# A change to a kernel

A Trainium2 kernel in raw Bass. Each change is traced through the code before it is run; then its result is given, and at the end why.

## The inputs

From the reference program:

~~~python
kernel_name = 'mk_cond_resid_d2_seqx_r4_969e3c'
~~~

The reference program's inputs, by name, type and shape:

~~~text
x: float32 [2, 1024, 256]
fside_Bx8_0: float32 [2, 8]
condB_sharedgateprob: float32 [2]
itok_B_0_2: int32 [2]
L0_cond_Wg: float32 [8, 256, 1024]
L0_cond_Wu: float32 [8, 256, 1024]
L0_cond_Wd: float32 [8, 1024, 256]
L0_cond_Sg: float32 [256, 1024]
L0_cond_Su: float32 [256, 1024]
L0_cond_Sd: float32 [1024, 256]
L1_cond_W1: float32 [256, 64]
L1_cond_b1: float32 [64]
L1_cond_v: float32 [64]
~~~

## The kernel

This version passes the check below. Parts that the changes do not touch are left out, as marked.

~~~python
import itertools
from contextlib import ExitStack
from math import prod
import concourse.bass as bass
from concourse import mybir
F32 = mybir.dt.float32
F32R = mybir.dt.float32r
I32 = mybir.dt.int32
ALU = mybir.AluOpType
ACT = mybir.ActivationFunctionType
AX_X = mybir.AxisListType.X
P = 128
# ... lines 13 to 16 left out
NP = 7
def cond_resid_kernel(nc, x, fside, shared_gate, prompt_type, Wg, Wu, Wd, Sg, Su, Sd, W1, b1, v, out):
    B, S, D = x.shape
    E, _, F = Wg.shape
    A = W1.shape[1]
    KD = D // P
    NT = S // BANK
# ... lines 24 to 26 left out
    PAIR = 2
    LAG = 2
    HB = LAG + 1
    WR = 3
    DR = 3
    DN = 8
    RAWS = 2
# ... lines 34 to 42 left out
    NU = len(uses)
# ... lines 44 to 50 left out
    round_at = {n - WR: n for n in range(WR, NU)}
    x_dram = x.rearrange("b (h j p) d -> b h p j d", p=P, j=PIECE)
    out_dram = out.rearrange("b (h j p) d -> b h p j d", p=P, j=PIECE)
    with ExitStack() as ctx:
# ... lines 55 to 86 left out
        w0_parts = place("w0_parts", [P, 2, NP - 2, P], F32R, l1_at[1])
# ... lines 88 to 95 left out
        raw = place("raw", [P, RAWS, 8, PAIR * P], F32, work_at)
# ... lines 97 to 134 left out
        zero = sb("zero", [P, 1])
        warm = sb("warm", [P, 1])
        ident = sb("ident", [P, P])
        before = sb("before", [P, P])
        after = sb("after", [P, P])
# ... lines 140 to 211 left out
        wq_kept = nc.dram_tensor("wq_kept", [NU, P, 2, NP, P], F32, kind="Internal").ap()
# ... lines 213 to 216 left out
        e_ps = bank("e_ps")
        v_both = banks("v_both", 2)
# ... lines 219 to 230 left out
        xT_done = sem("xT_done")
        xT_copied = sem("xT_copied")
        xT_own = sem("xT_own")
        s_done = [sem(f"s_done{b}") for b in range(B)]
        w0_stored = sem("w0_stored")
        xs_hi_done = [sem(f"xs_hi_done{b}") for b in range(B)]
        xs_split = [sem(f"xs_split{b}") for b in range(B)]
        staged_g = [sem(f"staged_g{s}") for s in range(RAWS)]
        staged_u = [sem(f"staged_u{s}") for s in range(RAWS)]
# ... lines 240 to 246 left out
        t_step = sem("t_step")
        gu0_hi_done = sem("gu0_hi_done")
        gu0_split = sem("gu0_split")
        gu1_hi_done = sem("gu1_hi_done")
        gu1_split = sem("gu1_split")
        gu_hi_done = sem("gu_hi_done")
        gu_split = sem("gu_split")
# ... lines 254 to 258 left out
        p_done = {q: sem(f"p{q}_done") for q in range(1, NP + 1)}
        seeded = sem("seeded")
# ... lines 261 to 359 left out
        def weights(i):
            return wq[:, i % WR, 0], wq[:, i % WR, 1]
# ... lines 362 to 365 left out
        UP0 = [w[:, 0:2, :] for w in weights(2)]
# ... lines 367 to 370 left out
        LAST = [[g_ps[:], v_ps[0]], [acc[0][1], e_ps[:]]]
        ATT = [[e_ps[:]], [acc[1][1][:, 0:BANK // 2], acc[1][0][:, 0:BANK // 2]]]
# ... lines 373 to 383 left out
            return c_hi[q][p % len(c_hi[q])][:], c_lo[q][p % len(c_lo[q])][:]
        CONST_STEPS = 6 + 6 + 12 + 4 + 6 + 6 + 2 + B * (6 + 6 + 3)
        SQ = {5: 0, 7: 1, 6: 2, 3: 3}
        X1_AT = 20
# ... lines 388 to 393 stand in the diff
            return s_tmp[SQ[q]][:]
        def x_source(b, q):
            if q in SQ:
                return sum_of(b, q)
# ... lines 398 to 402 left out
        def load_w(queue, m, w, tiles, rows, sem):
            e, f = uses[m * PAIR]
            n = len(tiles)
            s, at, cols = m % RAWS, tiles[0] * P, slice((f + tiles[0]) * P, (f + tiles[0] + n) * P)
            queue.dma_start(raw[:, s, rows, at:at + n * P],
                            w[e % E][:, cols].rearrange("(k p) f -> p k f", p=P)).then_inc(sem, 16)
        def load_gu(queue, m):
            g, u = (Wg, Wu) if uses[m * PAIR][0] < E else ([Sg], [Su])
            load_w(queue, m, g, range(PAIR), slice(1, 3), staged_g[m % RAWS])
            load_w(queue, m, u, range(PAIR), slice(0, 4, 3), staged_u[m % RAWS])
        MOVES = list(itertools.product(range(KD), range(P // CUT), range(P // CUT)))
        def move_x1(queue, b, n):
            k, a, c = MOVES[n]
            cols = slice(k * P + a * CUT, k * P + (a + 1) * CUT)
# ... lines 417 to 425 left out
        def load_x_cut(queue, k, a):
            rows = slice(a * CUT, (a + 1) * CUT)
# ... lines 428 to 430 left out
        def _(sp):
# ... lines 432 to 434 left out
            load_w(sp, 0, Wg, (1,), slice(1, 3), staged_g[0])
            load_w(sp, 0, Wu, (1,), slice(0, 4, 3), staged_u[0])
            for i in range(NJ // PIECE):
                sp.wait_ge(x_loaded[i], 16)
            load_gu(sp, 1)
            sp.dma_start(probs[:], fside.unsqueeze(0).broadcast_to([P, B, E])).then_inc(gates_loaded, 16)
            sp.dma_start(sg[:], shared_gate.unsqueeze(0).broadcast_to([P, B])).then_inc(gates_loaded, 16)
            load_d(sp, 0)
            load_d(sp, 1)
            sp.dma_start(ptype_i[:], prompt_type.unsqueeze(0).broadcast_to([P, B])).then_inc(l1_loaded, 16)
            sp.dma_start(W1_sb[:], W1.rearrange("(k p) a -> p k a", p=P)).then_inc(l1_loaded, 16)
            for t in range(NT):
                sp.dma_start(b1_sb[t * A:(t + 1) * A, :], b1.unsqueeze(1)).then_inc(l1_loaded, 16)
                sp.dma_start(v_sb[t * A:(t + 1) * A, t:t + 1], v.unsqueeze(1)).then_inc(l1_loaded, 16)
# ... lines 449 to 453 left out
            for n in range(NU):
                m = n // PAIR + RAWS
                if n == 0:
                    sp.wait_ge(gu0_split, 1)
# ... lines 458 to 470 stand in the diff
                        load_x_cut(sp, k, n - 4)
                if n % PAIR == 0 and n // PAIR >= KEEP:
                    keep_d(n // PAIR - KEEP)
            def fetch_d(p):
# ... lines 475 to 482 left out
            for n in range(NU):
# ... lines 484 to 489 left out
                if n == 0:
                    sp.wait_ge(w0_stored, 16)
                sp.dma_start(wq[:, i % WR].bitcast(F32), wq_kept[n]).then_inc(wq_fetched[i % WR], 16)
# ... lines 493 to 508 left out
        def _(pool):
# ... lines 510 to 515 left out
            def t_made(ins):
                t_steps[0] += 1
                ins.then_inc(t_step, 1)
                pool.wait_ge(t_step, t_steps[0])
            nc.gpsimd.memset(zero[:], 0.0).then_inc(ones_ready, 1)
# ... lines 521 to 524 left out
            def split(src, hi, lo, n, hi_done, hi_count, lo_done):
                nc.gpsimd.tensor_tensor(hi, src, zero[:, 0:1].unsqueeze(2).broadcast_to([P, n, P]),
                                        ALU.add).then_inc(hi_done, 1)
                pool.wait_ge(hi_done, hi_count)
                nc.gpsimd.tensor_tensor(lo, src, hi.bitcast(F32), ALU.subtract).then_inc(lo_done, 1)
            def combine(s, cols):
                w = raw[:, s, :, cols]
                n = cols.stop - cols.start
                t_made(nc.gpsimd.tensor_tensor(w[:, 4:6, :], w[:, 1:4:2, :],
                                               w[:, 0:1, :].broadcast_to([P, 2, n]), ALU.subtract))
                t_made(nc.gpsimd.tensor_tensor(w[:, 6, :], w[:, 3, :], w[:, 4, :], ALU.add))
                t_made(nc.gpsimd.tensor_tensor(w[:, 7, :], w[:, 2, :], w[:, 6, :], ALU.subtract))
            def split_d(n):
                if n == 0:
                    pool.wait_ge(staged_d[0], 16)
                own = slice(n * KD, (n + 1) * KD)
                hi, lo = wd[:, 0, 0, own, :], wd[:, 0, 1, own, :]
                nc.gpsimd.tensor_tensor(hi, raw_d[0][:, own, :], zero[:, 0:1].unsqueeze(2).broadcast_to([P, KD, P]),
                                        ALU.add).then_inc(d_hi_done, 1)
                pool.wait_ge(d_hi_done, n + 1)
                nc.gpsimd.tensor_tensor(lo, raw_d[0][:, own, :], hi.bitcast(F32), ALU.subtract).then_inc(d_split, 1)
            def rest_d(k):
                own = slice(0, PAIR * KD)
                pool.wait_ge(d_hi_done, PAIR + k)
                nc.gpsimd.tensor_tensor(wd[:, k % DR, 1, own, :], raw_d[k % RAWD][:, own, :],
                                        wd[:, k % DR, 0, own, :].bitcast(F32), ALU.subtract).then_inc(d_split, PAIR)
            td_steps = [0]
            def sums_d(k):
# ... lines 553 to 557 left out
                td_made(nc.gpsimd.tensor_tensor(w[:, 4:6, :], w[:, 1:4:2, :], w[:, 0:2, :], ALU.subtract))
                td_made(nc.gpsimd.tensor_tensor(w[:, 6, :], w[:, 3, :], w[:, 4, :], ALU.subtract))
                td_made(nc.gpsimd.tensor_tensor(w[:, 7, :], w[:, 2, :], w[:, 6, :], ALU.subtract))
            def rest_td(k):
                pool.wait_ge(td_hi_done, k + 1)
# ... lines 563 to 583 stand in the diff
                                                  pattern=[[sign, P]], channel_multiplier=-sign))
                const(nc.gpsimd.iota(lane_i[:], pattern=[[0, 1]], base=0, channel_multiplier=1))
                const(nc.gpsimd.iota(to_i[:], pattern=[[1, NJ]], base=0, channel_multiplier=0))
                const(nc.gpsimd.tensor_copy(lane[:], lane_i[:]))
                const(nc.gpsimd.tensor_copy(to[:], to_i[:]))
            def lanes():
                for at in LANES[1:]:
                    const(nc.gpsimd.tensor_scalar(lane[at:at + LANE, :], lane[at:at + LANE, :], -float(at), None, ALU.add))
# ... lines 592 to 594 left out
            def lane_parts():
                for k in range(3):
                    const(nc.gpsimd.tensor_tensor(lane[:], lane[:], lane_at[:, k:k + 1], ALU.subtract))
            def lane_signs():
                const(nc.gpsimd.tensor_scalar(first_lane[:], lane_at[:, 0:1], -1.0 / NJ, 1.0, ALU.mult, ALU.add))
                for low, sign, k in ((low_sum, sum_sign, 0), (low_carry, carry_sign, 1)):
                    const(nc.gpsimd.tensor_scalar(low[:], lane_at[:, k:k + 1], lane_at[:, k + 1:k + 2], 1.0 / NJ,
                                                  ALU.subtract, ALU.mult))
                    const(nc.gpsimd.tensor_scalar(sign[:], low[:], -2.0, 1.0, ALU.mult, ALU.add))
# ... lines 604 to 620 left out
            def biases():
                for flag, w in ((f_before, w_before), (f_after, w_after), (f_self, w_self)):
                    const(nc.gpsimd.tensor_scalar(flag[:], w[:], 1.0, -NEG_INF, ALU.subtract, ALU.mult))
                const(nc.gpsimd.tensor_tensor(cnt_slope[:], w_before[:], w_after[:], ALU.subtract))
                const(nc.gpsimd.tensor_scalar(cnt_rest[:], w_after[:], float(S - 1), None, ALU.mult))
                const(nc.gpsimd.tensor_tensor(cnt_rest[:], cnt_rest[:], w_self[:], ALU.add))
            def mask_of(b):
                one = slice(b, b + 1)
                const(nc.gpsimd.tensor_scalar(cnt[:, b, :], pos[:], cnt_slope[:, one], cnt_rest[:, one],
                                              ALU.mult, ALU.add))
                const(nc.gpsimd.tensor_scalar(mask[:, b, :], ident[:], w_self[:, one], None, ALU.mult))
                const(nc.gpsimd.tensor_scalar(mask_part[:], before[:], w_before[:, one], None, ALU.mult))
                const(nc.gpsimd.tensor_tensor(mask[:, b, :], mask[:, b, :], mask_part[:], ALU.add))
            def mask_after(b):
                const(nc.gpsimd.tensor_scalar(mask_part[:], after[:], w_after[:, b:b + 1], None, ALU.mult))
                const(nc.gpsimd.tensor_tensor(mask[:, b, :], mask[:, b, :], mask_part[:], ALU.add))
            def block_masks(b):
                one = slice(b, b + 1)
                for m, one_way, other_way in ((blk_mask, blk_before, blk_after), (blk_mask_to, blk_after, blk_before)):
                    const(nc.gpsimd.tensor_scalar(m[:, b, :], one_way[:], w_before[:, one], None, ALU.mult))
                    const(nc.gpsimd.tensor_scalar(blk_part[:], other_way[:], w_after[:, one], None, ALU.mult))
                    const(nc.gpsimd.tensor_tensor(m[:, b, :], m[:, b, :], blk_part[:], ALU.add))
            def mask_ends(b):
                for m in (mask[:, b, :], blk_mask[:, b, :], blk_mask_to[:, b, :]):
                    const(nc.gpsimd.tensor_scalar(m, m, 1.0, -NEG_INF, ALU.subtract, ALU.mult))
            def wide_mask():
                const(nc.gpsimd.tensor_copy(ident_r[:], ident[:]))
                const(nc.gpsimd.tensor_tensor(mask_wide[:], mask[:, 1, :].unsqueeze(1).broadcast_to([P, BANK // P, P]),
                                              zero[:, 0:1].unsqueeze(2).broadcast_to([P, BANK // P, P]), ALU.add))
            def make_gates():
                pool.wait_ge(gates_loaded, 2 * 16)
                nc.gpsimd.tensor_scalar(sg_rest[:], sg[:], -1.0, 1.0, ALU.mult, ALU.add).then_inc(gate_step, 1)
                nc.gpsimd.tensor_copy(gates[:, :, E:NEXP], sg[:].unsqueeze(2)).then_inc(gate_step, 1)
# ... lines 654 to 668 stand in the diff
                if n % PAIR == 0:
                    if k >= 1:
                        rest_d(k)
                    if k >= 1:
                        rest_td(k - 1)
# ... lines 674 to 680 left out
            def rest_carry(b, n):
                half = slice(n * BANK, (n + 1) * BANK)
                pool.wait_ge(carry_exp, b * NJ + (n + 1) * BANK // P)
                nc.gpsimd.tensor_tensor(carry_low[b][:], carry[b][:, half], low_carry[:, 0:1].broadcast_to([P, BANK]),
# ... lines 685 to 687 left out
                nc.gpsimd.tensor_tensor(carry_r[b][:, half], carry_low[b][:], carry_r[b][:, half].bitcast(F32),
                                        ALU.add).then_inc(carry_done, 1)
            def sums_h(p):
# ... lines 691 to 696 left out
                nc.gpsimd.tensor_tensor(s3[:], a_own[:], a21[p % 2][:], ALU.subtract).then_inc(sum_made["s3"], 1)
                pool.wait_ge(sum_made["s3"], p + 1)
                pool.wait_ge(h_done[1], i + 2)
                nc.gpsimd.tensor_tensor(a21[p % 2][:], a21[p % 2][:], a_own[:], ALU.add).then_inc(sum_made["s1"], 1)
                pool.wait_ge(c_split["s3"], p + 1)
                nc.gpsimd.tensor_tensor(s3[:], a_own[:], s3[:], ALU.subtract).then_inc(sum_made["s2"], 1)
# ... lines 703 to 705 left out
                nc.gpsimd.tensor_tensor(a12[:], a12[:], s3[:], ALU.subtract).then_inc(sum_made["s4"], 1)
            def join():
                joins = [0]
                def joined_to(d, t, src):
                    dst = xT[:, 1, d, t * BANK:(t + 1) * BANK]
                    joins[0] += 1
                    nc.gpsimd.tensor_tensor(dst, dst, src, ALU.add).then_inc(joined, 1)
# ... lines 713 to 720 left out
            def split_x1(n, part):
                two = slice(n * JB, (n + 1) * JB)
                if part == 0:
                    nc.gpsimd.tensor_tensor(x1_hi[:, two, :], x1[0][:, two, :],
                                            zero[:, 0:1].unsqueeze(2).broadcast_to([P, JB, XA]),
                                            ALU.add).then_inc(x1_rounded, 1)
                else:
                    pool.wait_ge(x1_rounded, n + 1 - NB // 2)
                    nc.gpsimd.tensor_tensor(x1_lo[:, two, :], x1[0][:, two, :], x1_hi[:, two, :].bitcast(F32),
                                            ALU.subtract).then_inc(x1_split, 1)
# ... lines 731 to 781 left out
            nc.gpsimd.tensor_tensor(pick[:], blk_pick[rows, :].unsqueeze(2).broadcast_to([2 * LANE, NJ, P]),
                                    zero[rows, 0:1].unsqueeze(2).broadcast_to([2 * LANE, NJ, P]),
                                    ALU.add).then_inc(pick_made, 1)
# ... lines 785 to 787 left out
            nc.gpsimd.tensor_tensor(prob_lo[:, half, :], probT[0][:, half, :], prob_hi[:, half, :].bitcast(F32),
                                    ALU.subtract).then_inc(prob_split, 1)
# ... lines 790 to 795 left out
            two = slice(blocks.start, blocks.stop)
            nc.gpsimd.tensor_tensor(x2[:, b, two, :], x2[:, b, two, :], x1[b][:, two, 0:D], ALU.add).then_inc(x1_added, 1)
        @block.scalar
        def _(act):
            load_x(act, 1)
            load_w(act, 0, Wg, (0,), slice(1, 3), first_g)
            load_w(act, 0, Wu, (0,), slice(0, 4, 3), first_u)
            act.wait_ge(ones_ready, 2)
            nc.scalar.activation(warm[:], zero[:], ACT.Silu).then_inc(warm_done, 1)
            def copy_xT(b, *blocks):
                for t, k in blocks:
                    act.wait_ge(xT_done, (b * NT + t) * KD + k + 1)
                    nc.scalar.activation(xT[:, b, k, t * BANK:(t + 1) * BANK], acc[k][t][:],
                                         ACT.Copy).then_inc(xT_copied, 1)
            def round_x(b, q):
                if (b, q) == (1, ROUNDED[1][0]):
                    act.wait_ge(w0_stored, 16)
                if q in SQ:
                    act.wait_ge(s_done[b], SQ[q] + 1)
                elif b == 0:
                    act.wait_ge(xT_done, BLOCK[q][0] * KD + BLOCK[q][1] + 1)
                else:
# ... lines 818 to 824 stand in the diff
                    act.wait_ge(p_done[3], n - WR + 1)
                    act.wait_ge(wq_stored[n % WR], n // WR * 16)
                s, j = n // PAIR % RAWS, n % PAIR
                part = slice(2 if n == 1 else 0, NP)
                nc.scalar.activation(weights(n)[0][:, part, :], raw[:, s, 1 + part.start:8, j * P:(j + 1) * P],
                                     ACT.Copy).then_inc(gu_hi_done, 1)
            def round_d(k):
# ... lines 832 to 835 left out
                own = slice(0, PAIR * KD)
# ... lines 837 to 840 left out
                                     ACT.Copy).then_inc(td_hi_done, 1)
            def seed(i):
                act.wait_ge(p_done[1], i + 1)
                if i >= NU + 2:
                    act.wait_ge(h_done[0], i - 1)
# ... lines 846 to 852 stand in the diff
                if i >= 2:
                    act.wait_ge(h_done[0], i - 1)
                nc.scalar.activation(silu0[:, i % 2, :], g_ps[:], ACT.Silu).then_inc(silu0_done, 1)
            def keep_p7(i):
                act.wait_ge(p_done[7], i + 1)
                if i > 1:
                    act.wait_ge(up1_done, i - 1)
                nc.scalar.activation(p7_sb[:], e_ps[:], ACT.Copy).then_inc(p7_copied, 1)
            def keep_v(i):
                act.wait_ge(p_done[6], i + 1)
                if i > 1:
                    act.wait_ge(gate1_done, i - 1)
                nc.scalar.activation(v_part[:], v_ps[i % 2][:], ACT.Copy).then_inc(v_copied, 1)
            def gate_second(i):
                if i == 0:
                    act.wait_ge(p_done[4], 1)
                else:
                    act.wait_ge(gate1_done, i)
                    act.wait_ge(h_done[1], i)
                nc.scalar.activation(silu1[:], gate1[:] if i else e_ps[:], ACT.Silu).then_inc(silu1_done, 1)
            def round_h(t, i):
                act.wait_ge(h_done[t], i + 1)
                if i >= HB:
                    act.wait_ge(down_done[t], i - HB + 1)
                nc.scalar.activation(h_hi[t][:, i % HB, :], h_of(t, i), ACT.Copy).then_inc(h_hi_done[t], 1)
            def round_c(q, p):
                hi = home(q, p)[0]
# ... lines 880 to 904 left out
                nc.scalar.activation(hi, src[:], ACT.Copy).then_inc(c_hi_done[q], 1)
# ... lines 906 to 912 left out
            def copy_col(b):
                act.wait_ge(col_done, b + 1)
                nc.scalar.activation(score_col[:, b, :].rearrange("p (n j) -> p n j", j=NJ),
                                     COL.unsqueeze(1).broadcast_to([P, P // NJ, NJ]), ACT.Copy).then_inc(col_ready, 1)
# ... lines 917 to 977 left out
            round_x(0, 1)
            round_x(0, 2)
            act.wait_ge(xT_done, KD + 1)
            nc.scalar.activation(X21[0], acc[0][1][:], ACT.Copy).then_inc(xs_hi_done[0], 1)
            act.wait_ge(xs_split[0], 1)
            copy_xT(0, BLOCK[1])
            round_x(0, 4)
            act.wait_ge(staged_g[0], 16)
            nc.scalar.activation(weights(1)[0][:, 0:2, :], raw[:, 0, 1:3, P:PAIR * P], ACT.Copy).then_inc(gu1_hi_done, 1)
            act.wait_ge(xs_split[0], 2)
            copy_xT(0, BLOCK[2])
            gate_first(0)
            round_x(0, 5)
            act.wait_ge(xs_split[0], ROUNDED[0].index(4) + 1)
# ... lines 992 to 1030 stand in the diff
                    round_c("s1", p - 1)
                    round_c("s2", p - 1)
                seed(i + 1)
                gate_second(i)
                first_bank(L1_STEP.get(i))
                if p:
                    round_c("s4", p - 1)
                gate_first(i + 1)
                if p == SPS:
                    round_c("s3", p)
                keep_p7(i + 1)
                round_c("a11", p)
                keep_v(i + 1)
                second_bank(L1_STEP.get(i))
            def odd(i, p):
                if p < SPS:
                    round_c("s3", p)
                if i + 1 < NG:
                    seed(i + 1)
# ... lines 1050 to 1052 left out
                gate_second(i)
                if i + 1 < NG:
                    gate_first(i + 1)
                round_c("a22", p)
                if i + 1 < NG:
                    keep_p7(i + 1)
                round_c("a12", p)
                if i + 1 < NG:
                    keep_v(i + 1)
# ... lines 1062 to 1095 left out
        def _(dve):
# ... lines 1097 to 1099 left out
            def combine_x(b, q):
                a11, a12, a21, a22 = (half_of(b, t, k) for t in range(NT) for k in range(KD))
                if b:
                    dve.wait_ge(xs_split[0], len(ROUNDED[0]))
                    dve.wait_ge(x_turned, KD * NT)
                dst = sum_of(b, q)
                if q == 5:
                    ins = nc.vector.scalar_tensor_tensor(out=dst, in0=a22 if b else acc[1][1][:], scalar=-1.0, in1=a21,
                                                         op0=ALU.mult, op1=ALU.subtract)
                elif q == 7:
                    ins = nc.vector.tensor_tensor(dst, a11, a21 if b else acc[0][1][:], ALU.subtract)
                elif q == 6:
                    dve.wait_ge(s_done[b], SQ[5] + 1)
                    ins = nc.vector.scalar_tensor_tensor(out=dst, in0=sum_of(b, 5), scalar=-1.0, in1=a11,
                                                         op0=ALU.mult, op1=ALU.subtract)
                else:
                    dve.wait_ge(s_done[b], SQ[6] + 1)
                    ins = nc.vector.tensor_tensor(dst, a12, sum_of(b, 6), ALU.subtract)
                ins.then_inc(s_done[b], 1)
            def turn_x(k, t):
                half = slice(t * BANK, (t + 1) * BANK)
                dve.wait_ge(x_cut_loaded[k], P // CUT * 16)
                nc.vector.transpose(xT[:, 1, k, half], x_cut[:, k, half]).then_inc(x_turned, 1)
            def rest_x(b, q):
                dve.wait_ge(xs_hi_done[b], ROUNDED[b].index(q) + 1)
                nc.vector.tensor_tensor(xs_lo[b][:, XQ[q], :], x_source(b, q),
# ... lines 1126 to 1131 stand in the diff
                nc.vector.tensor_tensor(lo[:, part, :], raw[:, s, 1 + part.start:8, j * P:(j + 1) * P],
                                        hi[:, part, :].bitcast(F32), ALU.subtract).then_inc(gu_split, 1)
            rest_x(0, 1)
            rest_x(0, 2)
            dve.wait_ge(xs_hi_done[0], ROUNDED[0].index(0) + 1)
            nc.vector.tensor_copy(half_of(0, 1, 0), acc[0][1][:]).then_inc(xT_own, 1)
            nc.vector.tensor_tensor(X21[1], acc[0][1][:], X21[0].bitcast(F32), ALU.subtract).then_inc(xs_split[0], 1)
            dve.wait_ge(xs_hi_done[0], ROUNDED[0].index(4) + 1)
            dve.wait_ge(xT_own, 1)
            combine_x(0, 5)
            rest_x(0, 4)
            dve.wait_ge(gu1_hi_done, 1)
            nc.vector.tensor_tensor(weights(1)[1][:, 0:2, :], raw[:, 0, 1:3, P:PAIR * P],
                                    weights(1)[0][:, 0:2, :].bitcast(F32), ALU.subtract).then_inc(gu1_split, 1)
            dve.wait_ge(xT_copied, COPIED.index(1) + 1)
            dve.wait_ge(xs_split[0], ROUNDED[0].index(0) + 1)
            combine_x(0, 7)
            rest_x(0, 5)
# ... lines 1150 to 1158 stand in the diff
            REST_X1 = {X1_AT + 9 + 2 * k: (q,) for k, q in enumerate(ROUNDED[1])}
            def gate_of(i):
                b, n = groups[i][:2]
                e = uses[n][0]
                return gates[:, b, e:e + 1]
            def second_gate(i):
                dve.wait_ge(p_done[4], i + 1)
                dve.wait_ge(v_copied, i)
                if i:
                    dve.wait_ge(silu1_done, i)
                nc.vector.tensor_tensor(gate1[:], e_ps[:], v_part[:], ALU.add).then_inc(gate1_done, 1)
            def second_up(i):
                dve.wait_ge(p_done[5], i + 1)
                dve.wait_ge(p7_copied, i)
                if 1 <= i <= PAIR:
                    dve.wait_ge(h_done[1], i)
                nc.vector.tensor_tensor(up1[:], v_ps[i % 2][:], p7_sb[:], ALU.add).then_inc(up1_done, 1)
            def hidden_second(i):
                dve.wait_ge(silu1_done, i + 1)
                if i:
                    dve.wait_ge(up1_done, i)
                else:
                    dve.wait_ge(p_done[3], 1)
                if i >= NU:
                    r, p = i - NU, (i - NU) // PAIR
                    if i == NU:
                        dve.wait_ge(gu_split, NU - 1)
                        dve.wait_ge(gu0_split, 3)
                        dve.wait_ge(d_split, NU)
                        dve.wait_ge(td_split, NU // PAIR)
                    if r % PAIR == 0:
                        dst = a21[p % 2]
                        if p >= 2:
                            dve.wait_ge(c_split["s1"], p - 1)
                    else:
                        dst = a_own
                        dve.wait_ge(c_split["a11"], p + 1)
                        if p < SPS:
                            dve.wait_ge(sum_made["s3"], p + 1)
                else:
                    dst = h1
                    if i:
                        dve.wait_ge(h_split[1], i)
                    else:
                        dve.wait_ge(gate_step, 3)
                nc.vector.scalar_tensor_tensor(out=dst[:], in0=silu1[:], scalar=gate_of(i), in1=up1[:] if i else UP0_BANK[:],
                                               op0=ALU.mult, op1=ALU.mult).then_inc(h_done[1], 1)
            def hidden_first(i):
                if i == 0:
                    dve.wait_ge(gate_step, 3)
                dve.wait_ge(silu0_done, i + 1)
                dve.wait_ge(p_done[3] if i else p_done[6], i + 1)
                if i < NU:
                    dst = v_ps[i % 2][:]
                else:
                    r, p = i - NU, (i - NU) // PAIR
                    if r % PAIR == 0:
                        dst = a_own[:]
                        if p:
                            dve.wait_ge(c_split["a22"], p)
                            dve.wait_ge(sum_made["s2"], p)
                    else:
                        dst = a12[:]
                        if p:
                            dve.wait_ge(c_split["s4"], p)
                nc.vector.scalar_tensor_tensor(out=dst, in0=silu0[:, i % 2, :], scalar=gate_of(i),
                                               in1=v_ps[i % 2][:], op0=ALU.mult, op1=ALU.mult).then_inc(h_done[0], 1)
            def rest_c(q, p):
                src = {"a11": a_own, "a22": a_own, "a12": a12, "s1": a21[p % 2], "s2": s3,
                       "s3": a21[p % 2] if p == SPS else s3, "s4": a12}[q]
                hi, lo = home(q, p)
                dve.wait_ge(c_hi_done[q], p + 1)
                nc.vector.tensor_tensor(lo, src[:], hi.bitcast(F32), ALU.subtract).then_inc(c_split[q], 1)
            def empty(i):
# ... lines 1233 to 1239 left out
                nc.vector.tensor_tensor(dst, TURN, dst, ALU.add).then_inc(emptied, 1)
            def rest_h(t, i):
                dve.wait_ge(h_hi_done[t], i + 1)
                nc.vector.tensor_tensor(h_lo[t][:, i % HB, :], h_of(t, i), h_hi[t][:, i % HB, :].bitcast(F32),
                                        ALU.subtract).then_inc(h_split[t], 1)
            def add_acc(t):
                half = slice(t * BANK, (t + 1) * BANK)
                dve.wait_ge(down_done[t], NU)
                for d in range(KD):
                    nc.vector.tensor_tensor(xT[:, 0, d, half], acc[d][t][:], xT[:, 0, d, half],
                                            ALU.add).then_inc(acc_read[t], 1)
            def last_adds():
                dve.wait_ge(res_step, 4)
                dve.wait_ge(emptied, LAST_TURN - FIRST_TURN + 1)
                for t, d, at, n in ((0, 0, 0, BANK), (0, 1, 0, BANK), (1, 0, 0, BANK),
# ... lines 1255 to 1259 left out
                    nc.vector.tensor_tensor(some, LAST[t][d][:, at:at + n], some, ALU.add).then_inc(acc_read[t], 1)
# ... lines 1261 to 1276 left out
                step_done("before", b, nc.vector.tensor_tensor_scan(
                    row_before[b][:, 1:P], row[b][:, 0:P - 1], row[b][:, 0:P - 1], NEG_INF, ALU.max, ALU.max))
                step_done("after", b, nc.vector.tensor_tensor_scan(
                    row_after[b][:, P - 2::-1], row[b][:, P - 1:0:-1], row[b][:, P - 1:0:-1], NEG_INF,
                    ALU.max, ALU.max))
# ... lines 1282 to 1344 left out
            def rest_sum(b):
                dve.wait_ge(sum_rounded, b + 1)
                nc.vector.scalar_tensor_tensor(out=blk_sum[:, b, :], in0=SUM[b], scalar=low_sum[:, 0:1],
                                               in1=blk_sum[:, b, :].bitcast(F32), op0=ALU.mult,
                                               op1=ALU.add).then_inc(sum_copied, 1)
            def finish(b, *parts):
                for k in parts:
                    blocks = PARTS[b][k]
                    j, n = blocks.start, b * NJ + blocks.start
                    some, at = slice(j, blocks.stop), slice(j % HEAD, j % HEAD + len(blocks))
# ... lines 1355 to 1360 left out
                    if (b, k) == SCALED:
                        continue
                    after_step(f"rden{j}", b)
                    for i in blocks:
                        nc.vector.scalar_tensor_tensor(out=x2[:, b, i, :], in0=pair[:, i % HEAD, 0:D],
                                                       scalar=rden[:, b, i:i + 1], in1=x1[b][:, i, 0:D],
                                                       op0=ALU.mult, op1=ALU.add).then_inc(out_done, 1)
# ... lines 1368 to 1379 left out
                elif k in (5, 6):
                    spread_out(0, k - 5)
            def second_layer_bank(k):
                if k == 3:
                    carried_maxima(0)
# ... lines 1385 to 1406 stand in the diff
                hidden_first(i)
                rest_h(1, i)
                rest_h(0, i)
                if i in TURN_X1:
                    turn_x(*TURN_X1[i])
                for q in COMBINE_X1.get(i, ()):
                    combine_x(1, q)
                for q in REST_X1.get(i, ()):
                    rest_x(1, q)
            def even(i, p):
                second_gate(i)
# ... lines 1418 to 1420 left out
                second_up(i)
                hidden_second(i)
                second_layer_bank(L1_STEP.get(i))
                if p == 0:
                    c12, c22 = into("s4", 1), into("s1", 1)
                    nc.vector.tensor_tensor(c12, c12, c22, ALU.subtract).then_inc(x_less, 1)
# ... lines 1427 to 1429 left out
                hidden_first(i)
# ... lines 1431 to 1449 left out
            def last_odd(i, p):
# ... lines 1451 to 1456 left out
                nc.vector.tensor_tensor(res[:], P_BANK["s2"], res[:], ALU.add).then_inc(res_step, 1)
# ... lines 1458 to 1460 left out
                nc.vector.tensor_tensor(p7_sb[:], P_BANK["s3"], res[:], ALU.add).then_inc(res_step, 1)
# ... lines 1462 to 1465 left out
                nc.vector.tensor_tensor(c11, P_BANK["a11"], c11, ALU.add).then_inc(res_step, 1)
                block_weights(0)
                dve.wait_ge(res_step, 2)
                nc.vector.tensor_tensor(c21, c21, p7_sb[:], ALU.add).then_inc(res_step, 1)
# ... lines 1470 to 1493 left out
        def _(pe):
            def transpose_x(t):
                n = NJ // NT
                for k in range(KD):
# ... lines 1498 to 1502 left out
                    mm.then_inc(xT_done, 1)
            def keep_busy(n, *banks):
                for k in range(n):
                    nc.tensor.matmul(banks[k % len(banks)][:], blank[:, 0:P], blank[:], start=True, stop=True)
# ... lines 1507 to 1510 left out
            def product(q, i, ps, start):
                b = groups[i][0]
                if i == first_of_b[b]:
                    pe.wait_ge(xs_split[b], XQ[q] + 1)
                elif i == 1:
                    pe.wait_ge(xs_split[0], ROUNDED[0].index(q) + 1)
                hi, lo = weights(i)
                three_pass(ps[:], hi[:, WQ[q], :], lo[:, WQ[q], :], xs_hi[b][:, XQ[q], :], xs_lo[b][:, XQ[q], :],
                           start, True).then_inc(p_done[q], 1)
            def first_group(first_half):
# ... lines 1521 to 1528 left out
                for ps, w, t, signals in steps:
                    for k in range(KD):
                        if ps is g_ps:
                            pe.wait_ge(gu0_split, 1)
                            pe.wait_ge(xs_split[0], k + 1)
                        elif ps is v_ps[0]:
                            pe.wait_ge(gu0_split, 2)
                        elif ps is e_ps and k == 0:
                            pe.wait_ge(xs_split[0], ROUNDED[0].index(0) + 1)
                        elif ps is e_ps:
                            pe.wait_ge(xs_split[0], ROUNDED[0].index(4) + 1)
                        else:
                            pe.wait_ge(xT_copied, COPIED.index(4) + 1)
# ... lines 1542 to 1545 left out
            def gate_start(i):
                if i == 1:
                    pe.wait_ge(gu1_split, 1)
                elif i < NU:
                    pe.wait_ge(gu_split, i)
# ... lines 1551 to 1559 left out
            def p7(i):
                if i == 1:
                    pe.wait_ge(gu_split, i)
# ... lines 1563 to 1576 left out
            def p3(i):
                pe.wait_ge(up1_done, i)
                product(3, i, v_ps[i % 2], False)
            def down(t, i):
                b, n, first, end = groups[i]
                pe.wait_ge(d_split, n + 1)
                if first and b == 0:
                    pe.wait_ge(xs_split[0], len(ROUNDED[0]))
                    pe.wait_ge(xT_own, 1)
                    pe.wait_ge(xT_copied, len(BLOCK))
# ... lines 1587 to 1703 left out
            def bank_free(n):
# ... lines 1705 to 1710 left out
                elif n >= len(POOLED):
                    if n - len(POOLED) in BY_ACT:
                        pe.wait_ge(scaled, BY_ACT.index(n - len(POOLED)) + 1)
# ... lines 1714 to 1766 left out
                    pe.wait_ge(silu0_done, L1_AT + L1_EVERY * k + 2)
                    score_rows(0)
            pe.wait_ge(blank_ready, 1)
            keep_busy(7, *v_ps)
            pe.wait_ge(ident_ready, 1)
# ... lines 1772 to 1778 stand in the diff
            gate_end(1)
            p7(1)
            p6(1)
            for i in range(1, NG):
                if i == L1_AT:
# ... lines 1784 to 1792 left out
                        own_sum("a11", p)
                        own_sum("s3", p)
                    else:
                        own_sum("s2", p)
                elif i >= LAG:
# ... lines 1798 to 1807 stand in the diff
                if i >= NU + LAG:
                    turn_sum(i)
                elif i >= LAG:
                    down(1, i - LAG)
            last_down(0, 1)
# ... lines 1813 to 1856 left out
~~~

## The check

Each version is built for the chip and then run in the instruction-level simulator with its race detector on. The run must end, and the outputs must be finite and agree with the reference within bounds. A version can fail by a data race, a semaphore race, a deadlock, NaN or inf, wrong values, a read of memory that it has not written, or a refusal by the build. The simulator fills memory that was never written with NaN and refuses most reads of bytes that still belong to an earlier tile.

## Change 1, to the kernel above

~~~diff
--- before.py
+++ after.py
@@ -388,6 +388,10 @@
         BLOCK = {1: (0, 0), 2: (0, 1), 4: (1, 1)}
         ROUNDED = ((1, 2, 0, 4, 5, 7, 6, 3), (1, 2, 7, 6, 4, 5, 3))
         COPIED = (1, 2, 4)
+        def sums_made(n):
+            singles = range(PAIR, 3 * PAIR)
+            before = n // PAIR if n not in singles else 1 + n - PAIR
+            return 3 * (before + 1 + (len(singles) // PAIR if n >= singles.stop else 0))
         def sum_of(b, q):
             if b == 0:
                 return {7: acc[0][1], 5: v_ps[1], 6: acc[0][0], 3: acc[1][0]}[q][:]
@@ -458,13 +462,13 @@
                     sp.dma_start(wq_kept[0][:, :, 0:2, :], wq[:, 0, :, 0:2, :].bitcast(F32)).then_inc(wq_stored[0], 16)
                     continue
                 sp.wait_ge(gu_split, n)
-                if n == 1:
-                    sp.wait_ge(gu0_split, 3)
-                    sp.dma_start(wq_kept[0][:, :, 2:NP, :], w0_parts[:].bitcast(F32)).then_inc(w0_stored, 16)
-                if n % PAIR == PAIR - 1 and m < NU // PAIR:
+                if n % PAIR == PAIR - 1 and PAIR < m < NU // PAIR:
                     load_gu(sp, m)
                 sp.dma_start(wq_kept[n], wq[:, n % WR].bitcast(F32)).then_inc(wq_stored[n % WR], 16)
-                if n == 1:
+                if n == 2:
+                    sp.wait_ge(gu0_split, 3)
+                    load_gu(sp, PAIR)
+                    sp.dma_start(wq_kept[0][:, :, 2:NP, :], w0_parts[:].bitcast(F32)).then_inc(w0_stored, 16)
                     load_d(sp, 2)
                 if 4 <= n < 4 + P // CUT:
                     for k in range(KD):
@@ -563,21 +567,37 @@
                 nc.gpsimd.tensor_tensor(wd[:, k % DR, 1, 4:DN, :], raw_d[k % RAWD][:, 4:DN, :],
                                         wd[:, k % DR, 0, 4:DN, :].bitcast(F32), ALU.subtract).then_inc(td_split, 1)
             def combine_pair(m):
-                s = m % RAWS
-                if m:
-                    pool.wait_ge(staged_g[s], (m // RAWS + 1) * 16)
-                    pool.wait_ge(staged_u[s], (m // RAWS + 1) * 16)
-                    combine(s, slice(0, PAIR * P))
-                    return
+                pool.wait_ge(staged_g[m % RAWS], (m // RAWS + 1) * 16)
+                pool.wait_ge(staged_u[m % RAWS], (m // RAWS + 1) * 16)
+                combine(m % RAWS, slice(0, PAIR * P))
+            def combine_one(n):
+                m, j = n // PAIR, n % PAIR
+                pool.wait_ge(staged_g[m % RAWS], (m // RAWS + 1) * 16)
+                pool.wait_ge(staged_u[m % RAWS], (m // RAWS + 1) * 16)
+                combine(m % RAWS, slice(j * P, (j + 1) * P))
+            def split_first():
                 hi, lo = weights(0)
-                w = raw[:, s, :, 0:P]
+                w = raw[:, 0, :, 0:P]
                 pool.wait_ge(first_g, 16)
                 split(w[:, 1:3, :], hi[:, 0:2, :], lo[:, 0:2, :], 2, gu0_hi_done, 1, gu0_split)
                 pool.wait_ge(first_u, 16)
                 split(w[:, 0:4:3, :], UP0[0], UP0[1], 2, gu0_hi_done, 2, gu0_split)
-                pool.wait_ge(staged_g[s], 16)
-                pool.wait_ge(staged_u[s], 16)
-                combine(s, slice(0, PAIR * P))
+            def parts_hi():
+                pool.wait_ge(xT_done, KD * NT)
+                nc.gpsimd.tensor_tensor(w0_parts[:, 0], raw[:, 0, 3:8, 0:P],
+                                        zero[:, 0:1].unsqueeze(2).broadcast_to([P, NP - 2, P]),
+                                        ALU.add).then_inc(gu0_hi_done, 1)
+            def parts_lo():
+                pool.wait_ge(gu0_hi_done, 3)
+                nc.gpsimd.tensor_tensor(w0_parts[:, 1], raw[:, 0, 3:8, 0:P], w0_parts[:, 0].bitcast(F32),
+                                        ALU.subtract).then_inc(gu0_split, 1)
+            def rest_w(n):
+                hi, lo = weights(n)
+                s, j = n // PAIR % RAWS, n % PAIR
+                pool.wait_ge(gu_hi_done, n)
+                pool.wait_ge(gu_split, n - 1)
+                nc.gpsimd.tensor_tensor(lo[:], raw[:, s, 1:8, j * P:(j + 1) * P], hi[:].bitcast(F32),
+                                        ALU.subtract).then_inc(gu_split, 1)
             def edges():
                 for m, sign in ((before, 1), (after, -1)):
                     const(nc.gpsimd.affine_select(out=m[:], in_=ones[:], compare_op=ALU.is_gt, fill=0.0, base=0,
@@ -654,15 +674,20 @@
                 pool.wait_ge(gate_step, 2)
                 nc.gpsimd.tensor_tensor(gates[:, :, 0:E], probs[:], sg_rest[:].unsqueeze(2).broadcast_to([P, B, E]),
                                         ALU.mult).then_inc(gate_step, 1)
+            split_first()
             combine_pair(0)
+            combine_one(2)
+            make_gates()
+            parts_hi()
+            combine_one(3)
+            parts_lo()
+            rest_w(3)
             for n in range(NU):
-                if n % PAIR == 0 and n + PAIR < NU:
+                if n == PAIR:
+                    combine_one(4)
+                    combine_one(5)
+                elif n % PAIR == 0 and n and n + PAIR < NU:
                     combine_pair(n // PAIR + 1)
-                if n == 0:
-                    make_gates()
-                if n == 0:
-                    pool.wait_ge(xT_done, KD * NT)
-                    split(raw[:, 0, 3:8, 0:P], w0_parts[:, 0], w0_parts[:, 1], NP - 2, gu0_hi_done, 3, gu0_split)
                 if n < PAIR:
                     split_d(n)
                 k = n // PAIR - 1
@@ -818,7 +843,7 @@
                     act.wait_ge(x_turned, BLOCK[q][1] * NT + BLOCK[q][0] + 1)
                 nc.scalar.activation(xs_hi[b][:, XQ[q], :], x_source(b, q), ACT.Copy).then_inc(xs_hi_done[b], 1)
             def round_w(n):
-                act.wait_ge(t_step, 3 * (n // PAIR + 1))
+                act.wait_ge(t_step, sums_made(n))
                 if n == 2:
                     act.wait_ge(p_done[3], 1)
                 if n >= WR:
@@ -846,7 +871,7 @@
                 elif i >= 2:
                     act.wait_ge(h_split[0], i - 1)
                 elif i == 1:
-                    act.wait_ge(xs_split[0], ROUNDED[0].index(5) + 1)
+                    act.wait_ge(s_done[0], SQ[6] + 1)
                 nc.scalar.activation(v_ps[i % 2][:], g_ps[:], ACT.Copy).then_inc(seeded, 1)
             def gate_first(i):
                 act.wait_ge(p_done[2], i + 1)
@@ -992,39 +1017,46 @@
             copy_xT(0, BLOCK[4])
             round_x(0, 7)
             round_w(1)
+            seed(1)
             round_x(0, 6)
+            gate_second(0)
+            round_w(2)
+            keep_p7(1)
+            gate_first(1)
+            round_h(0, 0)
+            keep_v(1)
+            round_x(0, 3)
+            seed(2)
+            round_w(3)
+            gate_second(1)
+            keep_p7(2)
+            gate_first(2)
+            round_h(1, 0)
+            keep_v(2)
+            round_h(0, 1)
+            seed(3)
+            round_h(1, 1)
             ROUND_X1 = {X1_AT + 8 + 2 * k: (q,) for k, q in enumerate(ROUNDED[1])}
-            for i in range(NU):
-                seed(i + 1)
-                if i == 0:
-                    round_w(2)
-                elif i == 1:
-                    round_w(3)
+            for i in range(PAIR, NU):
+                if i > PAIR:
+                    seed(i + 1)
                 gate_second(i)
-                if i == 0:
-                    round_x(0, 3)
-                elif i == PAIR:
+                if i == PAIR:
                     round_w(4)
                 gate_first(i + 1)
-                if i < PAIR:
-                    keep_p7(i + 1)
-                    round_h(0, i)
-                    keep_v(i + 1)
-                    round_h(1, i)
-                else:
-                    round_h(1, i)
-                    keep_p7(i + 1)
-                    round_h(0, i)
-                    keep_v(i + 1)
-                if i in round_at and i > 1:
+                round_h(1, i)
+                keep_p7(i + 1)
+                round_h(0, i)
+                keep_v(i + 1)
+                if i in round_at:
                     round_w(round_at[i])
                 for q in ROUND_X1.get(i, ()):
                     round_x(1, q)
                 if i == PAIR:
                     round_td(0)
-                if i % PAIR and i > 1:
+                if i % PAIR:
                     round_td(i // PAIR)
-                elif i and i % PAIR == 0:
+                else:
                     round_d(i // PAIR)
             def even(i, p):
                 if p:
@@ -1126,6 +1158,8 @@
                                         xs_hi[b][:, XQ[q], :].bitcast(F32), ALU.subtract).then_inc(xs_split[b], 1)
             def rest_w(n):
                 dve.wait_ge(gu_hi_done, n)
+                if n == PAIR + 2:
+                    dve.wait_ge(gu_split, n - 1)
                 hi, lo = weights(n)
                 s, j = n // PAIR % RAWS, n % PAIR
                 part = slice(2 if n == 1 else 0, NP)
@@ -1150,9 +1184,6 @@
             combine_x(0, 6)
             rest_x(0, 7)
             rest_w(1)
-            dve.wait_ge(xs_hi_done[0], ROUNDED[0].index(6) + 1)
-            dve.wait_ge(xT_copied, COPIED.index(2) + 1)
-            combine_x(0, 3)
             rest_x(0, 6)
             COMBINE_X1 = {X1_AT + 2 * k: (q,) for k, q in enumerate(SQ)}
             TURN_X1 = {X1_AT - 8 + 2 * k * NT + 2 * t: (k, t) for k in range(KD) for t in range(NT)}
@@ -1385,22 +1416,27 @@
                     block_args(0)
                 elif k in (6, 7):
                     prob_args(0, k - 6)
-            for i in range(NU):
-                if i == 0:
-                    rest_w(2)
-                    rest_x(0, 3)
+            hidden_first(0)
+            rest_w(2)
+            dve.wait_ge(xT_copied, COPIED.index(2) + 1)
+            combine_x(0, 3)
+            rest_h(0, 0)
+            second_gate(1)
+            hidden_second(0)
+            second_up(1)
+            rest_x(0, 3)
+            hidden_first(1)
+            rest_h(1, 0)
+            rest_h(0, 1)
+            hidden_second(1)
+            second_up(2)
+            second_gate(2)
+            for i in range(PAIR, NU):
+                if i == PAIR:
+                    rest_h(1, 1)
                 else:
                     second_gate(i)
                     second_up(i)
-                if 1 <= i <= PAIR:
-                    rest_h(1, i - 1)
-                    if i == 1:
-                        rest_w(3)
-                if i < PAIR:
-                    hidden_first(i)
-                    hidden_second(i)
-                    rest_h(0, i)
-                    continue
                 hidden_second(i)
                 if i - 1 in round_at:
                     rest_w(round_at[i - 1])
@@ -1772,7 +1808,6 @@
             transpose_x(0)
             keep_busy(2, *v_ps)
             transpose_x(1)
-            keep_busy(2, e_ps)
             first_group(True)
             gate_start(1)
             first_group(False)
@@ -1798,10 +1833,13 @@
                     down(0, i - LAG)
                 if i + 1 < NG:
                     gate_end(i + 1)
-                p3(i)
+                if i > 1:
+                    p3(i)
                 if i + 1 < NG:
                     p7(i + 1)
                     p6(i + 1)
+                if i == 1:
+                    p3(i)
                 second_bank(L1_STEP.get(i))
                 if i == NG - 1:
                     last_down(0, 0)
~~~

### Trace

1. The diff in order.
- `sums_made(n)`: new `t_step` target for `round_w`.
- SP: `load_gu(2)` and the `w0_parts` store move from n=1 to n=2. Touches raw slot 0, `staged_g[0]`, `staged_u[0]`, `w0_stored`.
- Pool helpers: `combine_one`, `split_first`, `parts_hi`, `parts_lo`, and a Pool `rest_w` (`gu_split`).
- Pool order: groups 2 to 5 are combined singly; `rest_w(3)` runs on Pool.
- ACT: `round_w` waits `sums_made(n)`; `seed(1)` waits `s_done[0]` instead of `xs_split[0]`.
- ACT: groups 0 and 1 unrolled, and the loop starts at PAIR.
- DVE: `rest_w(4)` gets a `gu_split` wait; `combine_x(0, 3)` moves and loses an `xs_hi_done` wait; groups 0 and 1 unrolled.
- PE: one `keep_busy` removed; at i=1 `p3` follows `p7(2)` and `p6(2)`.

2. Does `sums_made` match what Pool produces? Each combine makes three `t_step` increments. Pool order gives pair 0: 3, group 2: 6, group 3: 9, group 4: 12, group 5: 15, pair 3 (at n=4): 18. The function gives n=0,1: 3; n=2: 6; n=3: 9; n=4: 12; n=5: 15; n=6,7: 3*(3+1+2)=18. The counts agree, and for later pairs each adds 3.

3. Is raw slot 0 overwritten too early? `load_gu(sp, PAIR)` follows `gu_split >= 2` and `gu0_split >= 3`. `rest_w(1)` is the last DVE reader (count 1), and `parts_lo` is the third `gu0_split`. ACT's `round_w(1)` precedes `rest_w(1)` through `gu_hi_done`. Then `staged_g[0]` reaches 32, which is what `combine_one(4)` asks: (2//2+1)*16. Slot 1: n=3 gives m=3, allowed by `PAIR < m`, after `gu_split >= 3`, so after Pool's `rest_w(3)`. Both slots are safe.

4. Can two engines on `gu_split` confuse a waiter? DVE makes 1 and 2; Pool's `rest_w(3)` waits `gu_split, n - 1` = 2; DVE's `rest_w(4)` waits 3. Each value has one possible producer. `lo` of wq slot 0 is written after `gu_hi_done >= 3`, and ACT's `round_w(3)` had waited `p_done[3] >= 1` and `wq_stored[0] >= 16`. Shapes: raw rows 1:8 are seven, and `hi` is seven. The operands are SBUF, so GpSimd may touch them.

5. Does `seed(1)` overwrite `v_ps[1]` while sum 5 is live? Sum 5 is read by `rest_x(0, 5)` and by `combine_x(0, 6)`. The new wait is `s_done[0] >= 3`, signalled by `combine_x(0, 6)`, which stands after `rest_x(0, 5)` on DVE; the Trainium skill calls that queue strict FIFO with a drain between operations. ACT's own `round_x(0, 5)` is earlier on ACT. The new wait is the stronger one needed for the earlier position.

6. Does `combine_x(0, 3)` collide with ACT, having lost `xs_hi_done`? It reads sum 6 in `acc[0][0]`, which ACT reads in `round_x(0, 6)`; by the Trainium skill's PSUM page even two reads of one bank collide. `rest_x(0, 6)` now stands before it and waits `xs_hi_done[0] >= ROUNDED[0].index(6) + 1`. The destination `acc[1][0]` keeps `xT_copied >= 2`. Closed by the moved neighbour.

7. Is there a cycle in the unrolled start? ACT: `seed(1)` needs P1 of group 1 and `s_done` 3; `gate_second(0)` needs `p_done[4] >= 1`; `round_w(2)` needs `t_step` 6; `keep_p7(1)`, `gate_first(1)` need PE. `round_h(0, 0)` needs `hidden_first(0)`, DVE's first item, which needs `gate_step` 3 from `make_gates`, placed before Pool's wait on round 3. `keep_v(1)` needs p6(1), hence `rest_x(0, 6)`, already done. `round_x(0, 3)` needs `s_done` 4, which DVE makes after `rest_w(2)`.

8. Next: DVE `rest_h(0, 0)` follows `round_h(0, 0)`. `second_gate(1)` needs `v_copied` 1; `hidden_second(0)` makes `h_done[1]` 1, which `second_up(1)` waits for. `rest_x(0, 3)` follows `round_x(0, 3)`. `hidden_first(1)` needs `p_done[3] >= 2`; PE reaches `p3(1)` after gate_end(2), p7(2), p6(2), which need `seed(2)`. `seed(2)` needs `h_split[0] >= 1`, already made. `rest_h(1, 0)` needs ACT `round_h(1, 0)`, behind `round_w(3)` (`t_step` 9), `keep_p7(2)` (`up1_done` 1) and `gate_first(2)`. All were supplied earlier.

9. `rest_h(0, 1)` needs `round_h(0, 1)` after `keep_v(2)` (`p_done[6] >= 3`, `gate1_done >= 1`). `hidden_second(1)` has `silu1_done` 2, `up1_done` 1 and `h_split[1]` 1. `second_up(2)` needs `h_done[1]` 2 and P5(2). `seed(3)` needs `h_split[0]` 2, made by `rest_h(0, 1)`, and P1(3), which needs `gu_split` 3 from Pool. Pool waits only for `gu_hi_done` 3. No cycle appears.

10. Does the loop begin without gaps? ACT has done `seed(3)`, `round_h(1, 1)`, `keep_v(2)`; i=2 skips the seed and does `gate_second(2)`, `round_w(4)`. DVE at i=2 does `rest_h(1, 1)`, having done second_up and `second_gate(2)`; then `rest_w(round_at[1])` = 4. At i=2 Pool combines groups 4 and 5 after SP's load. Each helper runs once per group.

11. Does p7 overwrite `e_ps` before `second_gate` reads it? Formerly `p3(1)`'s `up1_done >= 1` stood before `p7(2)`, and DVE's `second_gate(1)` came before `second_up(1)`. Now `p7(2)` precedes `p3(1)`, and `second_up(2)` precedes `second_gate(2)`, so `up1_done` 2 no longer implies `gate1_done` 2 for `p7(3)`. The body of `p7` past its `gu_split` line is left out. A wait of its own on `gate1_done` would close both; nothing printed shows it missing.

12. Bank and buffer reuse in the PE swap: `p6(2)` goes to `v_ps[0]`, `p3(1)` to `v_ps[1]`, so they do not meet. `hidden_first(1)` writes `v_ps[1]` after `p_done[3] >= 2`, and `second_gate(1)` has already waited for the ACT copy of it (`v_copied` 1). `seed(2)` writes `v_ps[0]` after `rest_h(0, 0)`. The removed `keep_busy` only wrote dummy data.

13. Weighing: counts and slot reuse close on printed waits, and no cycle appears in the unrolled order. The riskiest new access whose line is printed is the early `seed(1)` into `v_ps[1]`, closed by `act.wait_ge(s_done[0], SQ[6] + 1)`. An open point is the hidden wait in `p7`; if it were absent, a PSUM race would follow. The forecast is a pass.

Verdict before the run: it passes the check (chance of passing: 79 in 100).

### Result

The version passed the check. It also gave the right result on a Trainium2 chip.

## Why change 1 passed

A near version failed with a data race:

~~~text
PsumBankConflict: PSUM bank conflict (core 0): Activation WRITE(v_both) and the earlier DVE READ(v_both) both use PSUM bank 7, partitions 0-31, and nothing orders them: the earlier instruction is DVE instruction #11 and engine Activation is only synchronized with DVE instructions through #10.
[cut]
~~~

From that version to this one:

~~~diff
--- before.py
+++ after.py
@@ -872,5 +872,5 @@
                     act.wait_ge(h_split[0], i - 1)
                 elif i == 1:
-                    act.wait_ge(xs_split[0], ROUNDED[0].index(5) + 1)
+                    act.wait_ge(s_done[0], SQ[6] + 1)
                 nc.scalar.activation(v_ps[i % 2][:], g_ps[:], ACT.Copy).then_inc(seeded, 1)
             def gate_first(i):
~~~

The riskiest place is ACT's early `seed(1)`, which writes `v_ps[1]`. `sum_of(0, 5)` is that bank, and DVE reads it twice: in `rest_x(0, 5)`, then in `combine_x(0, 6)`.

The near version waited `xs_split[0]` for `ROUNDED[0].index(5) + 1` = 5, which `rest_x(0, 5)` signals. `combine_x(0, 6)` follows it on DVE and was not covered. The message fits: ACT writes `v_both`, DVE instruction #11 reads it, and ACT is ordered only through #10. The likely pair is `rest_x(0, 5)` as #10 and `combine_x(0, 6)` as #11; they are adjacent on DVE, and the message does not name the source lines.

The passing line is `act.wait_ge(s_done[0], SQ[6] + 1)`, that is 3, signalled by `combine_x(0, 6)` itself. In the kernel before the change the weaker wait sufficed because `round_x(0, 6)` stood earlier on ACT, and it waits `s_done[b]` for `SQ[q] + 1` = 3. Here `seed(1)` moved ahead of it.

The rule, from the message and the skill's PSUM page: two engines on one bank and quadrant need an order. The skill page says the chip reports such a collision as an error; the near version on a chip is not run.

The trace in hindsight. Step 5 decided it: it named both readers of sum 5 and the wait on `s_done[0] >= 3`, the line that differs from the near version.

Step 9 is false in "Pool waits only for `gu_hi_done 3`": Pool's `rest_w(3)` also has `pool.wait_ge(gu_split, n - 1)`, value 2, as step 4 itself recorded. DVE's `rest_w(2)` supplies it earlier, so no cycle follows.

Step 11 rested on left-out lines of `p7`. The pass shows that the checker found no `e_ps` conflict there, without showing which line orders it. The other recounted values hold, among them the `t_step` targets 3, 6, 9, 12, 15, 18.

To carry over. When a PSUM write is moved earlier on its engine, list every reader of that bank on the other engine and check that the wait covers the last of them, since a wait that stood between the old and new positions may have been what covered it.
